# A change to a kernel

A Trainium2 kernel in Tile for eight cores. Each change is traced through the code before it is run; then its result is given, and at the end why.

## The inputs

From the reference program:

~~~python
kernel_name = 'mk_xattn_seq_d1_seqx_r4_dbc7b7'
~~~

The reference program's inputs, by name, type and shape, before any split over the cores:

~~~text
x: bfloat16 [16, 128, 320]
ctx_2048: bfloat16 [16, 128, 512]
L0_xattn_to_q_w: bfloat16 [320, 320]
L0_xattn_to_k_w: bfloat16 [512, 320]
L0_xattn_to_v_w: bfloat16 [512, 320]
L0_xattn_to_k_object_w: bfloat16 [512, 320]
L0_xattn_to_v_object_w: bfloat16 [512, 320]
L0_xattn_to_k_others_w: bfloat16 [512, 320]
L0_xattn_to_v_others_w: bfloat16 [512, 320]
L0_xattn_to_k_ip_w: bfloat16 [512, 320]
L0_xattn_to_v_ip_w: bfloat16 [512, 320]
L0_xattn_to_out_w: bfloat16 [320, 320]
L0_xattn_to_out_b: bfloat16 [320]
~~~

## The kernel

This version passes the check below.

~~~python
import concourse.bass as bass
from concourse import mybir
from concourse.libnrt import (
    PhysicalAddress,
    get_dma_mask_from_physical,
    logical_to_physical_core_id,
)
BF = mybir.dt.bfloat16
F32 = mybir.dt.float32
I32 = mybir.dt.int32
U32 = mybir.dt.uint32
AF = mybir.ActivationFunctionType
ALU = mybir.AluOpType
AX = mybir.AxisListType
ET = mybir.EngineType
ALL = [list(range(8))]
MESH = ("core_a", "core_b", "hbm")
SAFE = 64.0
LO = [0, 77, 120, 124, 128]
SMALL = ["L0_xattn_to_k_object_w", "L0_xattn_to_k_others_w",
         "L0_xattn_to_v_object_w", "L0_xattn_to_v_others_w"]
def _tiles():
    out = []
    for g in (0, 1):
        out.append([[(j, 2 * g + ii, e, 8 * j + 2 * (2 * g + ii) + e, 4 * j + 2 * ii + e)
                     for j in (0, 1) for e in (0, 1)] for ii in (0, 1)])
    out.append([[(2, 2 + ii, e, 16 + 2 * ii + e, 2 * ii + e) for e in (0, 1)] for ii in (0, 1)])
    return out
TILES = _tiles()
def input_shard_spec():
    spec = {"x": (MESH, None, None)}
    for n in SMALL:
        spec[n] = (None, MESH)
    return spec
def kernel(tc, ins, outs):
    nc = tc.nc
    out = outs[0]
    x, ctx = ins["x"], ins["ctx_2048"]
    W = {k: ins["L0_xattn_" + k] for k in
         ("to_q_w", "to_k_w", "to_v_w", "to_k_ip_w", "to_v_ip_w", "to_out_w", "to_out_b")}
    with tc.manual_schedule(), \
            tc.tile_pool(name="c", bufs=1) as cp, \
            tc.tile_pool(name="z", bufs=1, space=bass.MemoryType.PSUM) as zp:
        T = lambda name, shape, dt=BF: cp.tile([128] + shape, dt, name=name)
        pairs = [zp.tile([128, 2, 512], F32, name="pair%d" % i) for i in range(4)]
        B = [pairs[i // 2][:, i % 2] for i in range(8)]
        def ring(ids):
            turn = [0]
            def take(shape, dt=F32):
                ap = B[ids[turn[0] % len(ids)]]
                turn[0] += 1
                if dt is not F32:
                    ap = ap.bitcast(dt)
                n = 1
                for d in shape:
                    n *= d
                ap = ap[:, 0:n]
                if len(shape) > 1:
                    names = "abc"[:len(shape)]
                    ap = ap.rearrange("p (%s) -> p %s" % (" ".join(names), " ".join(names)),
                                      **dict(zip(names, shape)))
                return ap
            return take
        S, O, M = ring([0, 1, 2, 3]), ring([4, 5]), ring([6, 7])
        ctxs = T("ctxs", [512])
        nc.scalar.dma_start(out=ctxs[:], in_=ctx[:, 77:85, :])
        wsm = T("wsm", [4, 4, 40])
        for m, n in enumerate(SMALL):
            [nc.sync, nc.scalar][m % 2].dma_start(out=wsm[:, m], in_=ins[n].rearrange("(p j) d -> p j d", j=4))
        pid = nc.sync.partition_id()
        ct = T("ct", [2, 512])
        nc.sync.dma_start(out=ct[:], in_=ctx[bass.ds(pid * 2, 2), :, :].rearrange("b t c -> t b c"))
        xs = T("xs", [2, 320])
        nc.scalar.dma_start(out=xs[:], in_=x.rearrange("b t c -> t b c"))
        wq = cp.tile([80, 4, 320], BF, name="wq")
        nc.scalar.dma_start(out=wq[:], in_=W["to_q_w"].rearrange("(p j) d -> p j d", j=4))
        wkt, wki, wvt, wvi = [T(n, [4, 320]) for n in ("to_k_w", "to_k_ip_w", "to_v_w", "to_v_ip_w")]
        def loadw(t, name):
            nc.sync.dma_start(out=t[:], in_=W[name].rearrange("(p j) d -> p j d", j=4))
        loadw(wkt, "to_k_w")
        loadw(wki, "to_k_ip_w")
        warm = T("warm", [1], F32)
        nc.gpsimd.memset(warm[:], 0.0)
        pmf = T("pmf", [128], I32)
        nc.gpsimd.iota(pmf[:], [[-1, 128]], base=0, channel_multiplier=1)
        nc.scalar.activation(warm[:], warm[:], AF.Exp)
        wz = T("wz", [512])
        nc.vector.memset(wz[:].bitcast(U32), 0)
        wps = M([512])
        def spin(n, cols=512):
            for _ in range(n):
                nc.tensor.matmul(wps[:, 0:cols], wz[:, 0:128], wz[:, 0:cols], start=True, stop=True)
        kvs = T("kvs", [2, 2, 320])
        nc.vector.memset(kvs[:].rearrange("p a b c -> p (a b c)").bitcast(U32), 0)
        ident = T("ident", [128])
        nc.vector.tensor_scalar(ident[:], pmf[:], 0, None, op0=ALU.is_equal)
        pidx = pmf[:, 0:1]
        pb = T("pb", [2], I32)
        nc.vector.tensor_scalar(pb[:, 0:1], pidx, 4, None, op0=ALU.bitwise_and)
        nc.vector.tensor_scalar(pb[:, 1:2], pidx, 16, None, op0=ALU.bitwise_and)
        msk = T("msk", [4], F32)
        nc.vector.tensor_scalar(msk[:, 0:1], pb[:, 0:1], 0, None, op0=ALU.is_equal)
        nc.vector.tensor_scalar(msk[:, 1:2], pb[:, 0:1], 4, None, op0=ALU.is_equal)
        nc.vector.tensor_scalar(msk[:, 2:3], pb[:, 1:2], 0, None, op0=ALU.is_equal)
        nc.vector.tensor_scalar(msk[:, 3:4], pb[:, 1:2], 16, None, op0=ALU.is_equal)
        cti = T("cti", [4, 2, 128])
        nc.vector.memset(cti[:].rearrange("p a b c -> p (a b c)").bitcast(U32), 0)
        vb = T("vb", [2, 20, 68])
        nc.vector.memset(vb[:].rearrange("p a b c -> p (a b c)").bitcast(U32), 0)
        vseg = vb[:, :, :, 0:64].rearrange("p b h (s d) -> p b h s d", d=16)
        on = T("on", [2, 3, 4, 128])
        nc.gpsimd.memset(on[:, :, 2, :, 64:128], 0.0)
        ot = T("ot", [2, 3, 128])
        nc.gpsimd.memset(ot[64:128, :, 2], 1.0)
        gat = T("gat", [8, 2, 320])
        ctsT = T("ctsT", [4, 128])
        ctT = T("ctT", [4, 2, 77])
        xt = cp.tile([80, 4, 2, 128], BF, name="xt")
        fidx = T("fidx", [128], I32)
        nc.gpsimd.iota(fidx[:], [[1, 128]], base=0, channel_multiplier=0)
        ones = T("ones", [128])
        nc.gpsimd.memset(ones[:], 1.0)
        si = T("si", [6], I32)
        nc.gpsimd.iota(si[:], [[-4, 6]], base=128, channel_multiplier=1)
        spin(5)
        tp = O([4, 128], BF)
        for j in range(4):
            nc.tensor.transpose(tp[:, j], ctxs[:, j::4], ident[:])
        nc.vector.tensor_copy(ctsT[:], tp[:])
        ge = T("ge", [5], F32)
        for s, lo in enumerate(LO):
            nc.vector.tensor_scalar(ge[:, s:s + 1], pidx, lo, None, op0=ALU.is_ge)
        seg = T("seg", [4], F32)
        nc.vector.tensor_tensor(seg[:], ge[:, 0:4], ge[:, 1:5], op=ALU.subtract)
        nc.vector.tensor_copy(vb[:].rearrange("p b h c -> p (b h) c")[:, :, 64:68],
                              seg[:].unsqueeze(1).broadcast_to([128, 40, 4]))
        hp = T("hp", [129], I32)
        nc.vector.tensor_scalar(hp[:, 0:128], fidx[:], 4, None, op0=ALU.logical_shift_right)
        nc.vector.tensor_scalar(hp[:, 128:129], pidx, 4, None, op0=ALU.logical_shift_right)
        hpf = T("hpf", [1], F32)
        nc.vector.tensor_copy(hpf[:], hp[:, 128:129])
        blk = T("blk", [128])
        nc.vector.tensor_scalar(blk[:], hp[:, 0:128], hpf[:], None, op0=ALU.is_equal)
        spin(2)
        sp = O([4, 40])
        for j in range(4):
            nc.tensor.matmul(sp[:], ctsT[:, j], wsm[:, :, j], start=j == 0, stop=j == 3)
        stmp = T("stmp", [2, 40], F32)
        ssb = T("ssb", [2, 40])
        nc.vector.tensor_scalar(stmp[:], sp[:, 0::2], msk[:, 0:1], None, op0=ALU.mult)
        nc.vector.scalar_tensor_tensor(ssb[:], sp[:, 1::2], msk[:, 1:2], stmp[:],
                                       op0=ALU.mult, op1=ALU.add)
        with tc.collective(replica_groups=ALL, shared_outs=[kvs[:]], sems=1) as cc:
            tot = 0
            for w in (0, 1):
                tot += cc.remote_dma_broadcast_einops(
                    kvs[120:128, w].rearrange("q b (R d) -> q b R d", R=8), ssb[:, w],
                    remote_sem=cc.sems[0], rearrange="R (S b q) d -> S q b R d",
                    sizes={"b": 2, "q": 8})
            cc.wait_inc(cc.sems[0], tot, acquire=[kvs[:]])
        nc.vector.tensor_copy(wvt[:, 0, 0:1], ssb[:, 0, 0:1])
        loadw(wvt, "to_v_w")
        loadw(wvi, "to_v_ip_w")
        wo = T("wo", [3, 320])
        for j in (0, 1):
            nc.sync.dma_start(out=wo[64 * j:64 * j + 64, 0:2],
                              in_=W["to_out_w"][128 * j:128 * j + 128].rearrange("(g r) c -> r g c", g=2))
        nc.sync.dma_start(out=wo[0:64, 2], in_=W["to_out_w"][256:320])
        nc.sync.dma_start(out=wo[64:65, 2], in_=W["to_out_b"][:].unsqueeze(0))
        for b in (0, 1):
            xp = S([4, 128], BF)
            for j in range(4):
                nc.tensor.transpose(xp[0:80, j], xs[:, b, j::4], ident[:])
            nc.scalar.copy(xt[:, :, b], xp[0:80])
        spin(1)
        for b in (0, 1):
            tp = S([4, 128], BF)
            for j in range(4):
                nc.tensor.transpose(tp[:, j], ct[:, b, j::4], ident[:])
            nc.vector.tensor_copy(ctT[:, :, b], tp[:, :, 0:77])
            nc.scalar.copy(cti[:, :, b, 77:120], tp[:, :, 85:128])
        qT = T("qT", [3, 2, 128])
        amax = T("amax", [6], F32)
        kT = T("kT", [3, 2, 128])
        ke = [[T("ke%d%d" % (j, e), [2, 128]) for e in (0, 1)] for j in range(3)]
        for j in range(3):
            lo = min(128 * j, 192)
            qp = [O, O, M][j]([2, 128])
            for c in range(4):
                nc.tensor.matmul(qp[:], wq[:, c, lo:lo + 128], xt[:, c], start=c == 0, stop=c == 3)
            nc.scalar.copy(qT[:, j], qp[:])
            nc.vector.tensor_reduce(amax[:, j:j + 1], qT[:, j], axis=AX.XY, op=ALU.max, apply_absolute_value=True)
        kps = [S([2, 128]) for j in range(3)]
        for w, rhs, lo_, hi_ in ((wkt, ctT[:], 0, 77), (wki, cti[:, :, :, 77:120], 77, 120)):
            for j in range(3):
                lo = min(128 * j, 192)
                for c in range(4):
                    nc.tensor.matmul(kps[j][:, :, lo_:hi_], w[:, c, lo:lo + 128], rhs[:, c],
                                     start=c == 0, stop=c == 3)
        for j in range(3):
            lo = min(128 * j, 192)
            for b in (0, 1):
                nc.tensor.matmul(kps[j][:, b, 120:128], kvs[:, 0, b, lo:lo + 128], ident[:, 120:128],
                                 start=True, stop=True)
            nc.scalar.copy(kT[:, j], kps[j][:])
            if j < 2:
                for e in (0, 1):
                    nc.vector.tensor_scalar(ke[j][e][:], kT[:, j], msk[:, 2 + e:3 + e], None, op0=ALU.mult)
        def vproj(s, b, bank, between=lambda: None):
            m = 77 if s == 0 else 128
            vp = bank[:, 0:320].rearrange("p (a b) -> p a b", a=20)
            for c in range(4):
                nc.tensor.matmul(vp[0:m], [ctT, cti][s][:, c, b, 0:m], [wvt, wvi][s][:, c],
                                 start=c == 0, stop=c == 3)
                between()
            return vseg[0:m, b, :, s], vp[0:m]
        steps = [(b, g) for b in (0, 1) for g in range(3)]
        st = {}
        osb = T("osb", [2, 320])
        def scores(n, pair, shift=None):
            b, g = steps[n]
            st[n] = [pairs[pair][:, ii].rearrange("p (k q) -> p k q", q=128) for ii in (0, 1)]
            for k in range(len(TILES[g][0])):
                for ii in (0, 1):
                    j, i, e, h, slot = TILES[g][ii][k]
                    r = slice(32 * i, 32 * i + 32)
                    nc.tensor.matmul(st[n][ii][:, k], ke[j][e][r, b], qT[r, j, b], start=True, stop=shift is None)
                    if shift is not None:
                        nc.tensor.matmul(st[n][ii][:, k], shift[0][r, 2 * j + e], shift[1][r, b],
                                         start=False, stop=True)
                yield
        pt = [T("pt%d" % n, [2, 4, 128]) for n in range(6)]
        rl = [T("rl%d" % n, [8, 4], F32) for n in range(6)]
        def expo(n):
            m = len(TILES[steps[n][1]][0])
            for ii in (0, 1):
                nc.scalar.activation(pt[n][:, ii, 0:m], st[n][ii][:, 0:m], AF.Exp, scale=0.25)
        om = {}
        def omat(n, pair):
            b, g = steps[n]
            om[n] = pairs[pair][:].rearrange("p a (h c) -> p (a h) c", c=128)
            for ii in (0, 1):
                for k, (j, i, e, h, slot) in enumerate(TILES[g][ii]):
                    nc.tensor.matmul(om[n][:, slot, 0:68], pt[n][:, ii, k], vb[:, b, h], start=True, stop=True)
        def recip(n):
            m = 2 * len(TILES[steps[n][1]][0])
            nc.vector.reciprocal(rl[n][:, 0:m], om[n][:, 0:m, 64:68])
        def norm(n):
            b, g = steps[n]
            m = 2 * len(TILES[g][0])
            nc.vector.tensor_tensor(
                on[:, b, g, :, 0:16 * m].rearrange("p s (h d) -> p h s d", d=16),
                om[n][:, 0:m, 0:64].rearrange("p h (s d) -> p h s d", d=16),
                rl[n][:, 0:m].unsqueeze(3).broadcast_to([128, m, 4, 16]), op=ALU.mult)
        def comb(ns, bank):
            op = bank.rearrange("p (g t) -> p g t", t=128)
            for n in ns:
                b, g = steps[n]
                for s in range(4):
                    nc.tensor.matmul(op[:, g], on[:, b, g, s], ident[:], start=s == 0, stop=s == 3)
            return b, op
        def trans(b_op, gs):
            b, op = b_op
            m = 64 if 2 in gs else 128
            nc.scalar.copy(ot[0:m, b, gs[0]:gs[-1] + 1], op[0:m, gs[0]:gs[-1] + 1])
        fp = {}
        def proj(b, g, pair, evac=(nc.vector.tensor_copy, nc.scalar.copy)):
            if g < 0:
                fp[b] = [pairs[pair][:, c, 0:160] for c in (0, 1)]
            for c in (0, 1):
                cs = slice(160 * c, 160 * c + 160)
                if g < 0:
                    nc.tensor.matmul(fp[b][c], ident[:], xs[:, b, cs], start=True, stop=False)
                    continue
                m = 128 if g < 2 else 65
                nc.tensor.matmul(fp[b][c], ot[0:m, b, g], wo[0:m, g, cs], start=False, stop=g == 2)
                if g == 2:
                    evac[c](osb[:, b, cs], fp[b][c])
        for b in (0, 1):
            for s in (2, 3):
                nc.gpsimd.tensor_scalar(vseg[96:128, b, :, s],
                                        kvs[96:128, 1, b].rearrange("p (h d) -> p h d", d=16),
                                        seg[96:128, s:s + 1], None, op0=ALU.mult)
        def maxima(b):
            negm = T("negm%d" % b, [4, 8, 4])
            nc.vector.memset(negm[:], 0.0)
            for banks in TILES:
                for heads in banks:
                    sq = S([4, 128])
                    for k, (j, i, e, h, slot) in enumerate(heads):
                        r = slice(32 * i, 32 * i + 32)
                        nc.tensor.matmul(sq[:, k], qT[r, j, b], ke[j][e][r, b], start=True, stop=True)
                    n, i, t = len(heads), heads[0][1], 2 * heads[0][0]
                    for s in range(4):
                        nc.vector.tensor_reduce(negm[:, i, t:t + n, s], sq[:, 0:n, LO[s]:LO[s + 1]],
                                                axis=AX.X, op=ALU.max, negate=True)
            tp = M([128], BF)
            nc.tensor.transpose(tp[:], negm[:].rearrange("p i s t -> p (i s t)"), ident[:])
            nc.vector.tensor_copy(negT[:, b], tp[:])
        def run(*gens):
            gens = list(gens)
            while gens:
                gens = [g for g in gens if next(g, run) is not run]
        def exact():
            sm = T("sm", [6], I32)
            nc.vector.tensor_scalar(sm[:], si[:], 31, None, op0=ALU.bitwise_and)
            ind = T("ind", [6, 128])
            for s in range(4):
                nc.vector.tensor_scalar(ind[:, :, LO[s]:LO[s + 1]],
                                        sm[:].unsqueeze(2).broadcast_to([128, 6, LO[s + 1] - LO[s]]),
                                        s, None, op0=ALU.is_equal)
            for b in (0, 1):
                maxima(b)
                for g in range(3):
                    n = 3 * b + g
                    run(scores(n, 1, (ind, negT)))
                    expo(n)
                    omat(n, 2)
                    recip(n)
                    norm(n)
                    trans(comb([n], B[6]), [g])
                for g in range(-1, 3):
                    proj(b, g, 0)
        negT = T("negT", [2, 128])
        def send(cc):
            for arm in tc.SwitchCoreId([ET.Pool], n=128):
                rank = arm.logical % 8
                phys = lambda r: logical_to_physical_core_id(arm.logical - rank + r, arm.node_id_4)
                dst = phys(0)
                pa_ = PhysicalAddress.from_phys(dst, node_id=arm.node_id_4)
                if rank:
                    cc.rebase()
                for b in (0, 1):
                    if rank:
                        cc.remote_dma(gat[:, rank, b], osb[:, b], remote_sem=cc.sems[2 * b + rank // 4],
                                      dma_engine_mask=get_dma_mask_from_physical(phys(rank), dst),
                                      pid=pa_.pnc, routing_id=pa_.rid)
        def receive(cc):
            for arm in tc.SwitchCoreId([ET.Pool], n=128):
                rank = arm.logical % 8
                phys = lambda r: logical_to_physical_core_id(arm.logical - rank + r, arm.node_id_4)
                dst = phys(0)
                if rank == 0:
                    cc.wait_entry_barrier(synchronizes=[gat[:]])
                    for b in (0, 1):
                        for f, ranks in enumerate((range(1, 4), range(4, 8))):
                            n = sum(bin(get_dma_mask_from_physical(phys(r), dst)).count("1") for r in ranks)
                            cc.wait_inc(cc.sems[2 * b + f], n, acquire=[gat[:, ranks[0]:ranks[-1] + 1, b]])
        ok, cnti, aprod = T("ok", [3]), T("cnti", [1], I32), T("aprod", [3])
        def kmax(j):
            nc.vector.tensor_reduce(amax[:, 3 + j:4 + j], kT[:, j], axis=AX.XY, op=ALU.max, apply_absolute_value=True)
        bnd, cnt = B[6][:, 80:83], B[6][:, 84:85]
        def bound():
            nc.tensor.matmul(bnd, blk[:], aprod[:], start=True, stop=True)
        def within():
            nc.vector.tensor_scalar(ok[:], bnd, 4.0 * SAFE, None, op0=ALU.is_le)
        def count():
            for j in range(3):
                nc.tensor.matmul(cnt, ones[:], ok[:, j:j + 1], start=j == 0, stop=j == 2)
        def counted():
            nc.vector.tensor_copy(cnti[:], cnt)
        def main(cc):
            V, A = nc.vector.tensor_copy, nc.scalar.copy
            vt0 = vproj(0, 0, B[4])
            A(*vt0)
            s0 = scores(0, 0)
            vt1 = vproj(0, 1, B[5], lambda: next(s0, 0))
            run(s0)
            expo(0)
            for e in (0, 1):
                nc.vector.tensor_scalar(ke[2][e][:], kT[:, 2], msk[:, 2 + e:3 + e], None, op0=ALU.mult)
            V(*vt1)
            run(scores(1, 1))
            expo(1)
            vi0 = vproj(1, 0, B[6])
            V(*vi0)
            kmax(0)
            kmax(1)
            omat(0, 2)
            recip(0)
            run(scores(2, 0))
            expo(2)
            kmax(2)
            norm(0)
            nc.vector.tensor_tensor(aprod[:], amax[:, 0:3], amax[:, 3:6], op=ALU.mult)
            run(scores(3, 1))
            expo(3)
            omat(1, 3)
            bound()
            recip(1)
            within()
            norm(1)
            run(scores(4, 0))
            vi1 = vproj(1, 1, B[5])
            A(*vi1)
            expo(4)
            omat(2, 2)
            recip(2)
            norm(2)
            run(scores(5, 1))
            omat(3, 3)
            count()
            recip(3)
            counted()
            norm(3)
            c0 = comb([0, 1, 2], B[0])
            trans(c0, [0, 1])
            expo(5)
            trans(c0, [2])
            omat(4, 2)
            recip(4)
            safe = nc.values_load(cnti[0:1, 0:1], engines=(ET.PE, ET.Activation, ET.DVE, ET.Pool),
                                  min_val=0, max_val=384,
                                  skip_runtime_bounds_check_because="only compared with 384")
            omat(5, 3)
            recip(5)
            norm(4)
            for g in range(-1, 3):
                proj(0, g, 1, (A, A))
            with tc.If(safe == 384, preferred_fallthrough_block=True) as cmp:
                norm(5)
                c1 = comb([3, 4], B[0])
                trans(c1, [0, 1])
                proj(1, -1, 2)
                c1 = comb([5], B[1])
                trans(c1, [2])
                proj(1, 0, 2)
                proj(1, 1, 2)
                proj(1, 2, 2)
                send(cc)
            with cmp.Else():
                exact()
                send(cc)
            receive(cc)
        with tc.collective(replica_groups=ALL, shared_outs=[gat[:]], sems=4) as cc:
            main(cc)
        ov = out[:, :, :].rearrange("(r b) t c -> b t r c", b=2)
        with tc.If(pid == 0):
            for lo, hi in ((1, 4), (4, 8)):
                nc.sync.dma_start(out=ov[0][:, lo:hi], in_=gat[:, lo:hi, 0])
            for b in (0, 1):
                nc.sync.dma_start(out=ov[b][:, 0], in_=osb[:, b])
            for lo, hi in ((1, 4), (4, 8)):
                nc.sync.dma_start(out=ov[1][:, lo:hi], in_=gat[:, lo:hi, 1])
~~~

## The check

Each version is built for the chip and then run in the instruction-level simulator with its race detector on. The run must end, and the outputs must be finite and agree with the reference within bounds. A version can fail by a data race, a semaphore race, a deadlock, NaN or inf, wrong values, a read of memory that it has not written, or a refusal by the build. The simulator fills memory that was never written with NaN and refuses most reads of bytes that still belong to an earlier tile. Tile gives a tile its slot at its first write; tiles of one tag take their slots in the order in which the code first writes them, while other ready work may be reordered; a deadlock over slots is found when the kernel is built.

## Change 1, to the kernel above

~~~diff
--- before.py
+++ after.py
@@ -19,14 +19,13 @@
 LO = [0, 77, 120, 124, 128]
 SMALL = ["L0_xattn_to_k_object_w", "L0_xattn_to_k_others_w",
          "L0_xattn_to_v_object_w", "L0_xattn_to_v_others_w"]
-def _tiles():
-    out = []
-    for g in (0, 1):
-        out.append([[(j, 2 * g + ii, e, 8 * j + 2 * (2 * g + ii) + e, 4 * j + 2 * ii + e)
-                     for j in (0, 1) for e in (0, 1)] for ii in (0, 1)])
-    out.append([[(2, 2 + ii, e, 16 + 2 * ii + e, 2 * ii + e) for e in (0, 1)] for ii in (0, 1)])
-    return out
-TILES = _tiles()
+def _head(h):
+    return min(h // 8, 2), h % 8 // 2 + 2 * (h // 16), h % 2, h
+HEADS = [[[0, 1, 4, 5], [2, 3, 6]], [[8, 9, 12, 13], [10, 11, 7]], [[14, 16, 18], [17, 15, 19]]]
+TILES = [[[_head(h) for h in bank] for bank in tile] for tile in HEADS]
+FIRST, SIZE = [0, 7, 14], [7, 7, 6]
+ROWS = [[_head(h) for h in range(20) if _head(h)[1] == i and _head(h)[0] in js]
+        for i in range(4) for js in ((0, 1), (2,)) if i > 1 or js == (0, 1)]
 def input_shard_spec():
     spec = {"x": (MESH, None, None)}
     for n in SMALL:
@@ -42,8 +41,7 @@
             tc.tile_pool(name="c", bufs=1) as cp, \
             tc.tile_pool(name="z", bufs=1, space=bass.MemoryType.PSUM) as zp:
         T = lambda name, shape, dt=BF: cp.tile([128] + shape, dt, name=name)
-        pairs = [zp.tile([128, 2, 512], F32, name="pair%d" % i) for i in range(4)]
-        B = [pairs[i // 2][:, i % 2] for i in range(8)]
+        B = [zp.tile([128, 512], F32, name="bank%d" % i)[:] for i in range(8)]
         def ring(ids):
             turn = [0]
             def take(shape, dt=F32):
@@ -109,9 +107,8 @@
         nc.vector.memset(vb[:].rearrange("p a b c -> p (a b c)").bitcast(U32), 0)
         vseg = vb[:, :, :, 0:64].rearrange("p b h (s d) -> p b h s d", d=16)
         on = T("on", [2, 3, 4, 128])
-        nc.gpsimd.memset(on[:, :, 2, :, 64:128], 0.0)
         ot = T("ot", [2, 3, 128])
-        nc.gpsimd.memset(ot[64:128, :, 2], 1.0)
+        nc.gpsimd.memset(ot[96:128, :, 2], 1.0)
         gat = T("gat", [8, 2, 320])
         ctsT = T("ctsT", [4, 128])
         ctT = T("ctT", [4, 2, 77])
@@ -162,11 +159,9 @@
         loadw(wvt, "to_v_w")
         loadw(wvi, "to_v_ip_w")
         wo = T("wo", [3, 320])
-        for j in (0, 1):
-            nc.sync.dma_start(out=wo[64 * j:64 * j + 64, 0:2],
-                              in_=W["to_out_w"][128 * j:128 * j + 128].rearrange("(g r) c -> r g c", g=2))
-        nc.sync.dma_start(out=wo[0:64, 2], in_=W["to_out_w"][256:320])
-        nc.sync.dma_start(out=wo[64:65, 2], in_=W["to_out_b"][:].unsqueeze(0))
+        nc.sync.dma_start(out=wo[0:112, 0:2], in_=W["to_out_w"][0:224].rearrange("(g r) c -> r g c", g=2))
+        nc.sync.dma_start(out=wo[0:96, 2], in_=W["to_out_w"][224:320])
+        nc.sync.dma_start(out=wo[96:97, 2], in_=W["to_out_b"][:].unsqueeze(0))
         for b in (0, 1):
             xp = S([4, 128], BF)
             for j in range(4):
@@ -217,12 +212,14 @@
         steps = [(b, g) for b in (0, 1) for g in range(3)]
         st = {}
         osb = T("osb", [2, 320])
-        def scores(n, pair, shift=None):
+        def scores(n, banks, shift=None):
             b, g = steps[n]
-            st[n] = [pairs[pair][:, ii].rearrange("p (k q) -> p k q", q=128) for ii in (0, 1)]
-            for k in range(len(TILES[g][0])):
+            st[n] = [B[i].rearrange("p (k q) -> p k q", q=128) for i in banks]
+            for k in range(4):
                 for ii in (0, 1):
-                    j, i, e, h, slot = TILES[g][ii][k]
+                    if k >= len(TILES[g][ii]):
+                        continue
+                    j, i, e, h = TILES[g][ii][k]
                     r = slice(32 * i, 32 * i + 32)
                     nc.tensor.matmul(st[n][ii][:, k], ke[j][e][r, b], qT[r, j, b], start=True, stop=shift is None)
                     if shift is not None:
@@ -232,47 +229,47 @@
         pt = [T("pt%d" % n, [2, 4, 128]) for n in range(6)]
         rl = [T("rl%d" % n, [8, 4], F32) for n in range(6)]
         def expo(n):
-            m = len(TILES[steps[n][1]][0])
             for ii in (0, 1):
+                m = len(TILES[steps[n][1]][ii])
                 nc.scalar.activation(pt[n][:, ii, 0:m], st[n][ii][:, 0:m], AF.Exp, scale=0.25)
         om = {}
-        def omat(n, pair):
+        def omat(n, bank):
             b, g = steps[n]
-            om[n] = pairs[pair][:].rearrange("p a (h c) -> p (a h) c", c=128)
+            om[n] = B[bank][:, 0:68 * SIZE[g]].rearrange("p (h c) -> p h c", c=68)
             for ii in (0, 1):
-                for k, (j, i, e, h, slot) in enumerate(TILES[g][ii]):
-                    nc.tensor.matmul(om[n][:, slot, 0:68], pt[n][:, ii, k], vb[:, b, h], start=True, stop=True)
+                for k, (j, i, e, h) in enumerate(TILES[g][ii]):
+                    nc.tensor.matmul(om[n][:, h - FIRST[g]], pt[n][:, ii, k], vb[:, b, h], start=True, stop=True)
         def recip(n):
-            m = 2 * len(TILES[steps[n][1]][0])
-            nc.vector.reciprocal(rl[n][:, 0:m], om[n][:, 0:m, 64:68])
+            nc.vector.reciprocal(rl[n][:, 0:SIZE[steps[n][1]]], om[n][:, :, 64:68])
         def norm(n):
             b, g = steps[n]
-            m = 2 * len(TILES[g][0])
+            m = SIZE[g]
             nc.vector.tensor_tensor(
                 on[:, b, g, :, 0:16 * m].rearrange("p s (h d) -> p h s d", d=16),
-                om[n][:, 0:m, 0:64].rearrange("p h (s d) -> p h s d", d=16),
+                om[n][:, :, 0:64].rearrange("p h (s d) -> p h s d", d=16),
                 rl[n][:, 0:m].unsqueeze(3).broadcast_to([128, m, 4, 16]), op=ALU.mult)
         def comb(ns, bank):
-            op = bank.rearrange("p (g t) -> p g t", t=128)
+            op = B[bank].rearrange("p (g t) -> p g t", t=128)
             for n in ns:
                 b, g = steps[n]
+                m = 16 * SIZE[g]
                 for s in range(4):
-                    nc.tensor.matmul(op[:, g], on[:, b, g, s], ident[:], start=s == 0, stop=s == 3)
+                    nc.tensor.matmul(op[0:m, g], on[:, b, g, s, 0:m], ident[:], start=s == 0, stop=s == 3)
             return b, op
         def trans(b_op, gs):
             b, op = b_op
-            m = 64 if 2 in gs else 128
+            m = 16 * SIZE[gs[-1]]
             nc.scalar.copy(ot[0:m, b, gs[0]:gs[-1] + 1], op[0:m, gs[0]:gs[-1] + 1])
         fp = {}
-        def proj(b, g, pair, evac=(nc.vector.tensor_copy, nc.scalar.copy)):
+        def proj(b, g, banks, evac=(nc.vector.tensor_copy, nc.scalar.copy)):
             if g < 0:
-                fp[b] = [pairs[pair][:, c, 0:160] for c in (0, 1)]
+                fp[b] = [B[i][:, 0:160] for i in banks]
             for c in (0, 1):
                 cs = slice(160 * c, 160 * c + 160)
                 if g < 0:
                     nc.tensor.matmul(fp[b][c], ident[:], xs[:, b, cs], start=True, stop=False)
                     continue
-                m = 128 if g < 2 else 65
+                m = 16 * SIZE[g] + g // 2
                 nc.tensor.matmul(fp[b][c], ot[0:m, b, g], wo[0:m, g, cs], start=False, stop=g == 2)
                 if g == 2:
                     evac[c](osb[:, b, cs], fp[b][c])
@@ -284,16 +281,15 @@
         def maxima(b):
             negm = T("negm%d" % b, [4, 8, 4])
             nc.vector.memset(negm[:], 0.0)
-            for banks in TILES:
-                for heads in banks:
-                    sq = S([4, 128])
-                    for k, (j, i, e, h, slot) in enumerate(heads):
-                        r = slice(32 * i, 32 * i + 32)
-                        nc.tensor.matmul(sq[:, k], qT[r, j, b], ke[j][e][r, b], start=True, stop=True)
-                    n, i, t = len(heads), heads[0][1], 2 * heads[0][0]
-                    for s in range(4):
-                        nc.vector.tensor_reduce(negm[:, i, t:t + n, s], sq[:, 0:n, LO[s]:LO[s + 1]],
-                                                axis=AX.X, op=ALU.max, negate=True)
+            for row in ROWS:
+                sq = S([4, 128])
+                for k, (j, i, e, h) in enumerate(row):
+                    r = slice(32 * i, 32 * i + 32)
+                    nc.tensor.matmul(sq[:, k], qT[r, j, b], ke[j][e][r, b], start=True, stop=True)
+                n, i, t = len(row), row[0][1], 2 * row[0][0]
+                for s in range(4):
+                    nc.vector.tensor_reduce(negm[:, i, t:t + n, s], sq[:, 0:n, LO[s]:LO[s + 1]],
+                                            axis=AX.X, op=ALU.max, negate=True)
             tp = M([128], BF)
             nc.tensor.transpose(tp[:], negm[:].rearrange("p i s t -> p (i s t)"), ident[:])
             nc.vector.tensor_copy(negT[:, b], tp[:])
@@ -313,14 +309,14 @@
                 maxima(b)
                 for g in range(3):
                     n = 3 * b + g
-                    run(scores(n, 1, (ind, negT)))
+                    run(scores(n, (2, 3), (ind, negT)))
                     expo(n)
-                    omat(n, 2)
+                    omat(n, 4)
                     recip(n)
                     norm(n)
-                    trans(comb([n], B[6]), [g])
+                    trans(comb([n], 6), [g])
                 for g in range(-1, 3):
-                    proj(b, g, 0)
+                    proj(b, g, (0, 1))
         negT = T("negT", [2, 128])
         def send(cc):
             for arm in tc.SwitchCoreId([ET.Pool], n=128):
@@ -349,7 +345,7 @@
         ok, cnti, aprod = T("ok", [3]), T("cnti", [1], I32), T("aprod", [3])
         def kmax(j):
             nc.vector.tensor_reduce(amax[:, 3 + j:4 + j], kT[:, j], axis=AX.XY, op=ALU.max, apply_absolute_value=True)
-        bnd, cnt = B[6][:, 80:83], B[6][:, 84:85]
+        bnd, cnt = B[5][:, 480:483], B[5][:, 484:485]
         def bound():
             nc.tensor.matmul(bnd, blk[:], aprod[:], start=True, stop=True)
         def within():
@@ -362,71 +358,70 @@
         def main(cc):
             V, A = nc.vector.tensor_copy, nc.scalar.copy
             vt0 = vproj(0, 0, B[4])
-            A(*vt0)
-            s0 = scores(0, 0)
-            vt1 = vproj(0, 1, B[5], lambda: next(s0, 0))
-            run(s0)
+            V(*vt0)
+            run(scores(0, (0, 1)))
             expo(0)
             for e in (0, 1):
                 nc.vector.tensor_scalar(ke[2][e][:], kT[:, 2], msk[:, 2 + e:3 + e], None, op0=ALU.mult)
-            V(*vt1)
-            run(scores(1, 1))
-            expo(1)
+            run(scores(1, (2, 3)))
             vi0 = vproj(1, 0, B[6])
             V(*vi0)
             kmax(0)
+            vt1 = vproj(0, 1, B[7])
+            A(*vt1)
+            expo(1)
+            omat(0, 4)
+            recip(0)
+            run(scores(2, (0, 1)))
+            expo(2)
             kmax(1)
-            omat(0, 2)
-            recip(0)
-            run(scores(2, 0))
-            expo(2)
+            norm(0)
             kmax(2)
-            norm(0)
             nc.vector.tensor_tensor(aprod[:], amax[:, 0:3], amax[:, 3:6], op=ALU.mult)
-            run(scores(3, 1))
+            run(scores(3, (2, 3)))
             expo(3)
-            omat(1, 3)
+            omat(1, 5)
             bound()
             recip(1)
             within()
             norm(1)
-            run(scores(4, 0))
-            vi1 = vproj(1, 1, B[5])
+            run(scores(4, (0, 1)))
+            vi1 = vproj(1, 1, B[7])
             A(*vi1)
             expo(4)
-            omat(2, 2)
+            omat(2, 4)
             recip(2)
             norm(2)
-            run(scores(5, 1))
-            omat(3, 3)
+            run(scores(5, (2, 3)))
+            omat(3, 5)
             count()
             recip(3)
             counted()
             norm(3)
-            c0 = comb([0, 1, 2], B[0])
+            c0 = comb([0, 1, 2], 6)
             trans(c0, [0, 1])
             expo(5)
             trans(c0, [2])
-            omat(4, 2)
+            omat(4, 4)
             recip(4)
             safe = nc.values_load(cnti[0:1, 0:1], engines=(ET.PE, ET.Activation, ET.DVE, ET.Pool),
                                   min_val=0, max_val=384,
                                   skip_runtime_bounds_check_because="only compared with 384")
-            omat(5, 3)
+            omat(5, 5)
             recip(5)
             norm(4)
             for g in range(-1, 3):
-                proj(0, g, 1, (A, A))
+                proj(0, g, (0, 1), (A, A))
             with tc.If(safe == 384, preferred_fallthrough_block=True) as cmp:
                 norm(5)
-                c1 = comb([3, 4], B[0])
+                c1 = comb([3, 4], 7)
                 trans(c1, [0, 1])
-                proj(1, -1, 2)
-                c1 = comb([5], B[1])
+                proj(1, -1, (2, 3))
+                c1 = comb([5], 6)
                 trans(c1, [2])
-                proj(1, 0, 2)
-                proj(1, 1, 2)
-                proj(1, 2, 2)
+                proj(1, 0, (2, 3))
+                proj(1, 1, (2, 3))
+                proj(1, 2, (2, 3))
                 send(cc)
             with cmp.Else():
                 exact()
~~~

### Trace

1. Hunks in order.
- `_tiles` becomes `_head`, `HEADS`, `TILES`, `FIRST`, `SIZE`, `ROWS`: heads grouped 7/7/6, so a score bank gets 4 or 3 heads.
- `pairs` (four two-bank tiles) becomes eight one-bank tiles `B[0..7]`.
- The memset of `on` goes; the ones of `ot` start at row 96.
- `wo` is loaded as 112+112+96 rows, with the bias in row 96.
- `scores`, `expo`, `omat`, `recip`, `norm`, `comb`, `trans`, `proj` take bank numbers and sizes 7/7/6, and `om` packs 68 columns per head.
- `maxima` walks `ROWS`; `exact` names banks.
- `bnd`, `cnt` move from bank 6 to bank 5, columns 480 to 484.
- `main` reorders `vproj`, `kmax` and `expo` and renumbers banks.

2. Head indices. `_head(6)` = (0, 3, 0, 6), `_head(7)` = (0, 3, 1, 7), `_head(14)` = (1, 3, 0, 14), `_head(16)` = (2, 2, 0, 16), `_head(19)` = (2, 3, 1, 19). For j = 2 the tile holds channels 192 to 319 (`lo = min(128 * j, 192)`), so head 16 at channel 256 is row 64, i = 2. The HEADS lists hold 0-6, 7-13 and 14-19, each once. The indices hold.

3. Are the output rows consistent? `om[n][:, h - FIRST[g]]` puts head 7 in slot 0 of g = 1; `norm` writes `on[..., 0:112]`; `comb` reads `0:m` with m = 112 or 96. `wo[0:112, 0:2]` takes row g*112 + r, so head 7 sits at channel 112. For g = 2, `wo[0:96, 2]` starts at 224 = 14*16. `proj` uses m = 96 + 1 = 97 against `ot` row 96, which is 1.0, and the bias in `wo[96:97, 2]`. Values line up.

4. Does dropping the memset of `on` expose unwritten bytes? Columns 112:128 and 96:128 are never written, but `on[:, b, g, s, 0:m]` leaves them out. `trans` copies `op[0:m]` with m = 112 for [0, 1] and 96 for [2]; `comb` wrote those rows. `ot[96:128, :, 2]` is not overwritten, since `trans` for g = 2 stops at 96. Nothing unwritten is read.

5. PSUM sizes. `om` takes 68*7 = 476 fp32 columns, below 512. `bnd` at 480:483 and `cnt` at 484:485 lie beyond it. `omat(1, 5)` precedes `bound()` on TensorE; `start=True` clears bits and not data, so finished `om` values survive. `count()` issues its three matmuls with nothing between, so its accumulation stands. Each bank is its own tile, and ordering between engines is supplied by dependency tracking.

6. Bank reuse in `main`. `scores(2, (0, 1))` follows `expo(0)`; `scores(3, (2, 3))` follows `expo(1)`; `omat(2, 4)` follows `norm(0)`; `omat(3, 5)` follows `within` and `norm(1)`; `comb(..., 6)` follows the copy of `vi0`; `proj(0, -1, (0, 1))` follows `expo(4)`. `vt1` is copied before `omat(3, 5)` needs b = 1, and `vt0` and `vi0` before `omat(0, 4)`. `kmax` for all three j precedes `aprod`. `ke[2]` precedes `scores(2)`. The order is sound between engines.

7. `ROWS` in `maxima`: i = 0 gives heads 0, 1, 8, 9, with t = 0 and n = 4, each bank of one i; i = 2 adds [16, 17] with t = 4. Every `sq` bank comes from one 32-row strip, and reuse of the S ring waits for the reductions. This closes.

8. Now `scores`. The stationary and moving operands are `ke[j][e][r, b]` and `qT[r, j, b]` with r = 32i to 32i+32, so K = 32 and i picks the row tile of the array. Before the change, ii fixed i = 2g + ii, so one bank saw a single row tile per step. Is that still so? `scores(0, (0, 1))` issues:
- k = 0: head 0 (row tile 0, bank 0), head 2 (row tile 1, bank 1)
- k = 1: head 1 (row tile 0, bank 0), head 3 (row tile 1, bank 1)
- k = 2: head 4 (row tile 2, bank 0), head 6 (row tile 3, bank 1)
- k = 3: head 5 (row tile 2, bank 0)

Bank 0 takes row tile 0 and then row tile 2. Bank 1 takes 1 and then 3.

9. Does anything hold head 4 until head 1 has finished? Head 4 uses rows 64-95, which neither head 1 (rows 0-31) nor head 3 (rows 32-63) occupies. The Trainium skill's TensorE page says matmuls on different row groups run concurrently, starting about 4 ns apart, and N is 128 columns here. So head 4 streams into bank 0 columns 256:384 while head 1 still streams into 128:256, both over all four quadrants. Disjoint columns do not help: the PSUM page says different row tiles cannot access one bank at the same time, that software must synchronise them, and that two such writes raise a collision.

10. Does Tile insert the wait? Both are TensorE instructions on one tile, `bank0`. Two TensorE instructions get queue order alone, and queue order across row tiles is not completion order. No reader on another engine stands between k = 1 and k = 2, since `expo(0)` comes after the whole `run`. Nothing closes this.

11. Other steps. `scores(1, (2, 3))` has head 9 (row tile 0) and then head 12 (row tile 2) in bank 2, and head 11 (1) then head 7 (3) in bank 3: the same. For g = 2 the order is 14 (3, bank 0), 17 (2, bank 1), 16 (2, bank 0), 15 (3, bank 1), 18 (3, bank 0), 19 (3, bank 1). Head 16 shares rows with 17, which delays it past most of head 14, so overlap there is narrower. Steps 3 and 4 repeat the clear case.

12. Weighing. Layout, sizes, initialisation and cross-engine order hold. The one open fault is two row tiles writing one PSUM bank with no order, first at heads 1 and 4 in `scores(0, (0, 1))`, on every core. Values would be right if the simulator executed matmuls strictly one after another, so a pass depends on the detector ignoring pairs on TensorE. The forecast is a PSUM bank conflict reported as a data race.

Verdict before the run: it fails with a data race (chance of passing: 27 in 100).

### Result

The version failed with a data race.

~~~text
concourse.bass_interp.WorkerRaceCondition: Worker process crashed during simulation: 1 (exit code 1), 2 (exit code 1), 3 (exit code 1), 4 (exit code 1), 5 (exit code 1), 6 (exit code 1), 7 (exit code 1), 8 (exit code 1)
Worker 1 raised bass_rust.PsumBankConflict: PSUM bank conflict (core 0): PE WRITE(bank0_102) and the earlier PE WRITE(bank0_102) both use PSUM bank 0, partitions 0-31, and nothing orders them: the earlier instruction is PE instruction #162 and engine PE is only synchronized with PE instructions through #144. PSUM collision: two Tensor Engine matmuls from different row tiles (stationary operands at SBUF partitions 0 and 64, tiling mode 32x128) write the same PSUM bank quadrant (partitions 0-127 and 0-127) without ordering. The PE array runs different row tiles of one tiling mode concurrently; o [cut]
Prior Instruction I-333 :  PE Matmult out=[dt.float32@bank0_102_set+128:[[512, 128], [1, 128]]] in=[dt.bfloat16@qT_239_set:[[768, 32], [1, 128]], dt.bfloat16@ke01_243_set:[[256, 32], [1, 128]]] start_tensor_calc=True stop_tensor_calc=True tile_size=(32, 128) tile_position=(0, 0) ldweights=False  layer=timed_kernel
Current Instruction I-335 :  PE Matmult out=[dt.float32@bank0_102_set+256:[[512, 128], [1, 128]]] in=[dt.bfloat16@qT_239_set+49152:[[768, 32], [1, 128]], dt.bfloat16@ke00_242_set+16384:[[256, 32], [1, 128]]] start_tensor_calc=True stop_tensor_calc=True tile_size=(32, 128) tile_position=(64, 0) ldweights=False  layer=timed_kernel
Prior Instruction Traceback:
File "kernel.py", line 431, in kernel
main(cc)
File "kernel.py", line 362, in main
run(scores(0, (0, 1)))
File "kernel.py", line 299, in run
gens = [g for g in gens if next(g, run) is not run]
File "kernel.py", line 224
~~~

## Trying a fix

Steps 8 to 10 found it: I-333 is head 1 (`ke01`, partition 0, `bank0_102` +128) and I-335 head 4 (`ke00`, partition 64, +256). A repair can regroup `HEADS` so each bank has one row tile, keeping 7/7/6; slots and `wo` rows follow. Step 11's banks share the slip.

~~~diff
--- before.py
+++ after.py
@@ -22,7 +22,7 @@
 def _head(h):
     return min(h // 8, 2), h % 8 // 2 + 2 * (h // 16), h % 2, h
-HEADS = [[[0, 1, 4, 5], [2, 3, 6]], [[8, 9, 12, 13], [10, 11, 7]], [[14, 16, 18], [17, 15, 19]]]
+HEADS = [[[0, 1, 8, 9], [4, 5, 12]], [[2, 3, 10, 11], [6, 7, 14]], [[13, 16, 17], [15, 18, 19]]]
 TILES = [[[_head(h) for h in bank] for bank in tile] for tile in HEADS]
-FIRST, SIZE = [0, 7, 14], [7, 7, 6]
+ORDER, SIZE = [sorted(tile[0] + tile[1]) for tile in HEADS], [7, 7, 6]
 ROWS = [[_head(h) for h in range(20) if _head(h)[1] == i and _head(h)[0] in js]
         for i in range(4) for js in ((0, 1), (2,)) if i > 1 or js == (0, 1)]
@@ -160,6 +160,9 @@
         loadw(wvi, "to_v_ip_w")
         wo = T("wo", [3, 320])
-        nc.sync.dma_start(out=wo[0:112, 0:2], in_=W["to_out_w"][0:224].rearrange("(g r) c -> r g c", g=2))
-        nc.sync.dma_start(out=wo[0:96, 2], in_=W["to_out_w"][224:320])
+        for a, n in enumerate((32, 32, 32, 16)):
+            nc.sync.dma_start(out=wo[32 * a:32 * a + n, 0:2],
+                              in_=W["to_out_w"][64 * a:64 * a + 64].rearrange("(g r) c -> r g c", g=2)[0:n])
+        nc.sync.dma_start(out=wo[0:16, 2], in_=W["to_out_w"][208:224])
+        nc.sync.dma_start(out=wo[16:96, 2], in_=W["to_out_w"][240:320])
         nc.sync.dma_start(out=wo[96:97, 2], in_=W["to_out_b"][:].unsqueeze(0))
         for b in (0, 1):
@@ -239,5 +242,5 @@
             for ii in (0, 1):
                 for k, (j, i, e, h) in enumerate(TILES[g][ii]):
-                    nc.tensor.matmul(om[n][:, h - FIRST[g]], pt[n][:, ii, k], vb[:, b, h], start=True, stop=True)
+                    nc.tensor.matmul(om[n][:, ORDER[g].index(h)], pt[n][:, ii, k], vb[:, b, h], start=True, stop=True)
         def recip(n):
             nc.vector.reciprocal(rl[n][:, 0:SIZE[steps[n][1]]], om[n][:, :, 64:68])
~~~

The six score banks now hold i = 0, 2, 1, 3, 2, 3, one row tile each, and j = 2 heads stay in g = 2, after `ke[2]` exists. The sorted slots match `wo`: 0,1,4,5,8,9,12, then the same plus two, then 13 and 15 to 19. New risks are a wrong output row and three more DMAs. Code after `scores(0)` may hide another fault, though the other banks' accesses appear ordered, so a pass is likely. Chance of passing: 85 in 100.

The patched version passed the check.

The pass confirms the regrouped `HEADS`: each score bank has one row tile, so the patch cures the fault and adds no wait. It keeps 7/7/6 and gives up contiguous head groups and the two-piece weight load. The forecast's "three more DMAs" is wrong: `wo` goes from three loads to seven, four more. No printed result shows whether `exact()` ran, and the patched version was not run on a chip.

## Why change 1 failed

The rule stands in the message and on the PSUM page of the Trainium skill: different row tiles may not write one bank at once, and software must order them. Disjoint columns do not help.

Before the change, `_tiles` gave each score bank heads of one i, so one row tile filled it, and queue order was enough. The new `HEADS` puts heads 1 and 4, of the row tiles at partitions 0 and 64, into bank 0 of one step.

A chip is harmed too: the PSUM page measured error 1004 for such pairs at 4 or more fp32 columns.

The trace in hindsight. The verdict was right. Steps 8 to 10 decided it, naming heads 1 and 4 in bank 0, exactly the printed pair.

Step 8 is false in a detail: "ii fixed i = 2g + ii". In the old third group i was 2 + ii, so for g = 2 the formula's 4 + ii is wrong; one row tile per bank still holds.

Step 10's "queue order across row tiles is not completion order" is false as well: the TensorE page found matmuls, row tiles included, starting and ending in program order. What queue order does not do is hold head 4 until head 1 has finished, so their writes still overlap.

Step 11's "delays it past most of head 14" is an inference from the shared rows, and the failing run stopped before that sequence. The result settles step 12's doubt: the detector does check pairs of matmuls on TensorE. The further pairs of step 11 were not reached; the patched version has none of them.

To carry over. When a change regroups matmuls whose operands fill only part of the 128 rows, list the start partition of each operand per PSUM bank: two row tiles that write one quadrant of one bank with no ordering between them can collide, even at disjoint columns.
